# A change to a kernel

A Trainium2 kernel in raw Bass. Each change is traced through the code before it is run; then its result is given, and at the end why.

## The inputs

From the reference program:

~~~python
kernel_name = 'mk_prb_d2_jaxref_r4_2d0a06'
~~~

The reference program's inputs, by name, type and shape:

~~~text
L0_attn_seq_embeddings: float32 [8, 1024, 256]
L0_attn_in_proj_w: float32 [1024, 256]
L0_attn_conv_w: float32 [512, 1, 4]
L0_attn_conv_b: float32 [512]
L0_attn_x_proj_w: float32 [96, 512]
L0_attn_dt_proj_w: float32 [512, 64]
L0_attn_dt_proj_b: float32 [512]
L0_attn_A_log: float32 [512, 16]
L0_attn_D: float32 [512]
L0_attn_out_proj_w: float32 [256, 512]
L0_attn_ffn_w1: float32 [1024, 256]
L0_attn_ffn_b1: float32 [1024]
L0_attn_ffn_w2: float32 [256, 1024]
L0_attn_ffn_b2: float32 [256]
L0_ffn_scores: float32 [1024, 8]
L0_ffn_expert_weights: float32 [1024, 2]
L0_ffn_top_experts: int32 [1024, 2]
L0_ffn_w1: float32 [256, 2048]
L0_ffn_w2: float32 [2048, 256]
L1_attn_qkv_w: float32 [256, 768]
L1_attn_qkv_b: float32 [768]
L1_attn_w1_write: float32 [256, 64]
L1_attn_w2_write: float32 [256, 64]
L1_attn_w1_read: float32 [256, 64]
L1_attn_w2_read: float32 [256, 64]
L1_attn_memv_w: float32 [256, 256]
L1_attn_memv_b: float32 [256]
L1_attn_memg_w: float32 [256, 16]
L1_attn_memg_b: float32 [16]
L1_attn_mem_scale: float32 [16]
L1_attn_out_w: float32 [256, 256]
L1_attn_out_b: float32 [256]
L1_attn_J: float32 [6, 6]
L1_attn_decays: float32 [16]
L1_ffn_W1: float32 [1024, 256]
L1_ffn_b1: float32 [1024]
L1_ffn_W2: float32 [256, 1024]
L1_ffn_b2: float32 [256]
L1_ffn_scale: float32 []
~~~

## The kernel

This version passes the check below. Parts that the changes do not touch are left out, as marked.

~~~python
from contextlib import ExitStack
import concourse.bass as bass
from concourse import mybir
F32 = mybir.dt.float32
F32R = mybir.dt.float32r
BF16 = mybir.dt.bfloat16
ALU = mybir.AluOpType
ACT = mybir.ActivationFunctionType
AX_X = mybir.AxisListType.X
P = 128
B, S, D = 8, 1024, 256
NT = S // P
KD = D // P
HALF = 512
NC = S // HALF
TC = HALF // P
DI, NS, DTR, NCONV = 512, 16, 64, 4
MI = DI // P
FF = 1024
MF = FF // P
ME = 2048 // P
H, DH, NG = 16, 16, 8
VC = 2 * (DH + 1)
VW = 64
SLOTS = 3
VP = 32
VC1 = DH + 1
NPQ = 21
FCH = 3
FR = 7 * H
# ... lines 31 to 39 left out
    at, out = 0, {}
# ... lines 41 to 47 left out
def ring_plan(units, orders=None):
    plan, owner, turn = {}, {}, {"a": {}, "v": {}}
    for name, _, drainers in units if orders is None else ():
        for who in drainers:
# ... lines 52 to 54 left out
        for who, order in orders.items():
# ... lines 56 to 58 left out
    for n, (name, banks, drainers) in enumerate(units):
        need = {"a": 0, "v": 0}
        for bank in banks:
            for who, k in owner.get(bank, {}).items():
                need[who] = max(need[who], k)
        mine = {who: turn[who][name] for who in drainers}
        for bank in banks:
            owner[bank] = mine
        assert name not in plan
        plan[name] = (banks, n + 1, need, mine)
# ... lines 69 to 88 left out
MD = MI // ND
# ... lines 90 to 93 left out
DECAY_BANKS = (2, 3, 4, 5)
SIDE_BANKS = (6, 7)
MOE_BANKS = (2, 3, 4)
W_SLOTS = 6
# ... lines 98 to 141 left out
    at, out = 0.0, []
    for i in range(NH + 2):
        at = max(at, float(i * STEPS))
        for unit in side_units(i):
# ... lines 146 to 152 left out
def put(table, at, task, end=NH * STEPS):
# ... lines 154 to 209 left out
    for unit in prelude_units() + [u for u, _, _ in SIDE]:
# ... lines 211 to 217 left out
def max_chunks():
    return [(it, ch) for it in range(NT) for ch in range(it // TC + 1)]
def exp_chunks():
    return [(jt, ch) for ch in range(NC) for jt in range(TC * (ch + 1))]
def max_width(it, ch):
# ... lines 223 to 237 stand in the diff
        width = 2 * exp_width(jt, ch)
        if at + width > RING_COLS:
            at = 0
        need = max([n // 2 + 1 for n, (a, w, _) in enumerate(plan) if n >= len(plan) - 24 and a < at + width
                    and at < a + w], default=0)
        plan.append((at, width, need))
        at += width
    return plan
EXPS_AT = exps_plan()
# ... lines 247 to 421 stand in the diff
    ctx = ExitStack()
    with ctx:
        def sb(name, shape, dt=F32, where=ctx):
            return where.enter_context(nc.sbuf_tensor(name, shape, dt))
        def sem(name):
            return ctx.enter_context(nc.semaphore(name))
# ... lines 428 to 431 left out
        def place(at, *buffers):
# ... lines 433 to 460 left out
        xm1, delta1, du1, h0, _ = place(
            par1_at, ("xm1", [P, MI, HALF]), ("delta1", [P, MI, HALF]), ("du1", [P, MI, HALF]), ("h0", [P, MF, HALF]))
        yT, _ = place(raw_at, ("yT", [P, MI, HALF]))
        moe2, moe_h, _ = place(par1_at, ("moe2", [P, ME, D]), ("moe_h", [P, 3, HALF]))
        moe1, _ = place(par1_at + 3 * MI * HALF * 4, ("moe1", [P, KD, ME * P]))
        xm, delta, du, gate = (xm0, xm1), (delta0, delta1), (du0, du1), (gate0, gate1)
# ... lines 467 to 469 left out
        (w_l1, x_row, xn1, xT, ident_b, mask_b, ln1_stats, ln1_mv, ln1_rstd, l1_at) = place(
            arena_at, ("w_l1", [P, W_COLS - L0_COLS]), ("x_row", [P, NT, D]), ("xn1", [P, NT, D]),
            ("xT", [P, 2, KD, S + 1]), ("ident_b", [P, P], BF16), ("mask_b", [P, P], BF16),
            ("ln1_stats", [P, NT, 6]), ("ln1_mv", [P, NT, 2]), ("ln1_rstd", [P, NT]))
        assert arena_at + 4 * (W_COLS - L0_COLS) <= after_scan
        def weight(name, k=None):
            a, b = W_AT[name]
            v = w_l0[:, a:b] if b <= L0_COLS else w_l1[:, a - L0_COLS:b - L0_COLS]
# ... lines 478 to 492 stand in the diff
            ("feat_r", [P, TC, NPQ * H]), ("gsum", [FR, FCH, 1 + HALF]))
        linesT, jlines, _ = place(lines_at, ("linesT", [6 * H, HALF]), ("jlines", [P, TC, H, 6]))
        square, _ = place(lines_at, ("square", [P, TC, 2 * H, 6]))
        prod = xn1[0:FR, 0:FCH * HALF // D, :].rearrange("p a d -> p (a d)").rearrange("p (c n) -> p c n", c=FCH)
        g1, g2, h_at = place(body_at, ("g1", [P, KD, FF]), ("g2", [P, MF, D]))
        h1, _ = place(h_at, ("h1", [P, MF, HALF]))
        zT, _ = place(h_at, ("zT", [P, KD, S]))
        ps = ctx.enter_context(nc.psum_tensor("ps", [P, 8, 512], F32))
# ... lines 501 to 563 left out
        ring_filled = sem("ring_filled")
        drained_a = sem("drained_a")
        drained_v = sem("drained_v")
        xn_done = sem("xn_done")
# ... lines 568 to 573 stand in the diff
        outer_done = sem("outer_done")
        lines_read = sem("lines_read")
        lines_sq = sem("lines_sq")
        lines_sqrt = sem("lines_sqrt")
# ... lines 578 to 600 left out
        def claim(plan, unit):
            banks, _, need, _ = plan[unit]
# ... lines 603 to 607 left out
        def full(eng, plan, unit):
            banks, ready, _, _ = plan[unit]
            eng.wait_ge(ring_filled, ready)
            return ps[:, banks[0]:banks[-1] + 1, :].rearrange("p b n -> p (b n)")
        def drained(eng, plan, unit, who):
            eng.wait_ge(drained_a if who == "a" else drained_v, plan[unit][3][who])
# ... lines 614 to 633 left out
        def wide(ap, middle):
# ... lines 635 to 649 left out
        def _(sp):
# ... lines 651 to 697 left out
            sp.wait_ge(x_kept, 16 * B)
            end_round(sp, 1, leader=True)
            plan = L1_PLAN
            sp.wait_ge(setup1_p, 1)
            for task in SP_ORDER:
# ... lines 703 to 721 stand in the diff
                        for who in "av":
                            drained(sp, plan, ("qk", n // 4, i, NC - 1), who)
# ... lines 724 to 730 stand in the diff
                            j = 2 * (n % 4) + half
                            for r, part in enumerate(order):
                                src = hi if part == "h" else lo
                                row = 64 * half + DH * r
                                sp.dma_start(dst[row:row + DH, slot, :].bitcast(F32),
                                             src[DH * j:DH * (j + 1), :].bitcast(F32)).then_inc(signal[slot], 16)
                elif kind == "maxima":
                    for who in "av":
                        drained(sp, plan, ("mt", n), who)
                    for row, part in ((48, neg_hi), (49, neg_lo)):
                        sp.dma_start(qs[row:128:64, n % SLOTS, :].bitcast(F32).rearrange("h (i t) -> h i t", i=NT),
                                     part.bitcast(F32)).then_inc(neg_in[n % SLOTS], 16)
                elif kind == "resid":
                    if n:
                        sp.wait_ge(out_left, 16 * (NT // 2) * n)
                    sp.dma_start(x_row[:, :, :], resid[n + 1].rearrange("(t p) d -> p t d", p=P)).then_inc(resid_in, 16)
# ... lines 747 to 754 left out
        def _(pe):
            mm, tp = nc.tensor.matmul, nc.tensor.transpose
# ... lines 757 to 762 left out
            def side(unit):
                kind, j = unit[0], unit[1]
                bank = claim(L0_PLAN, unit)
                half = slice((j % NC) * HALF, (j % NC + 1) * HALF)
# ... lines 767 to 947 left out
            def dense(unit):
# ... lines 949 to 968 left out
                elif kind == "pb":
                    t, w = unit[2], weight("tb", KD)
                    for k in range(KD):
                        mm(bank[:, 0:D], xT[:, b % 2, k, tokens(t)], w[:, k, 0:D], start=(k == 0), stop=(k == KD - 1),
                           skip_group_check=True)
# ... lines 974 to 1000 left out
                elif kind == "zt":
                    c, k = unit[2:]
                    pe.wait_ge(z_done, NG * (b + 1))
                    for tt in range(TC):
                        last = tp(bank[:, tt * P:(tt + 1) * P], z[:, b % 2, TC * c + tt, k * P:(k + 1) * P], ident)
                elif kind == "wo":
                    w = weight("out", KD)
                    drained(pe, plan, ("zt", b, 2 * unit[2] // TC, KD - 1), "a")
                    for j in range(2):
                        t = 2 * unit[2] + j
                        for k in range(KD):
                            last = mm(bank[:, j * D:(j + 1) * D], zT[:, k, t * P:(t + 1) * P], w[:, k, :],
# ... lines 1013 to 1027 stand in the diff
                    for k in range(KD):
                        last = mm(bank, g1[:, k, m * P:(m + 1) * P], xT[:, b % 2, k, tokens(TC * c, HALF)],
                                  start=(k == 0), stop=(k == KD - 1))
                elif kind == "o":
                    c, tt = unit[2:]
                    drained(pe, plan, ("e2", b, MF // 2 - 1), "v")
                    pe.wait_ge(gelu1_done, NC * b + c + 1)
                    for m in range(MF):
                        last = mm(bank[:, 0:D], h1[:, m, tt * P:(tt + 1) * P], g2[:, m, :], start=(m == 0),
                                  stop=(m == MF - 1))
                last.then_inc(ring_filled, 1)
            for unit in PE_ORDER:
                if unit[0] in ("sm", "mt", "st", "pv", "ot"):
                    attend(unit)
# ... lines 1042 to 1045 left out
        def _(act):
            def f(out_, in_, func, **kw):
                return nc.scalar.activation(out_, in_, func, **kw)
# ... lines 1049 to 1056 left out
            def norm_tile(b, t):
                act.wait_ge(scale_done, b + 1)
                act.wait_ge(offset_done, b + 1)
                f(x_row0[:, t, :], x_row0[:, t, :], ACT.Identity, scale=ln_rstd[:, t:t + 1],
                  bias=ln_shift[:, t:t + 1]).then_inc(norm_done, 1)
# ... lines 1062 to 1152 left out
            banks = len(DECAY_BANKS)
            for k in range(NH * STEPS):
# ... lines 1155 to 1166 left out
                f(state_bank(k), delta[j % 2][:, e * MD + d, :], ACT.Exp,
                  scale=neg_a[:, (e * MD + d) * NS + n:(e * MD + d) * NS + n + 1]).then_inc(decay_done, 1)
# ... lines 1169 to 1175 left out
            for task in ACT_ORDER:
                kind, n = task[0], task[1]
                if kind == "st":
                    both = full(act, plan, task).rearrange("p (i n) -> p i n", i=2)[:, :, 0:exp_width(*task[2:])]
                    at, width, used = EXPS_AT[EXP_AT[task[1:]]]
                    if used:
                        act.wait_ge(pt_read, used)
                    f(exps[:, at:at + width].rearrange("p (i n) -> p i n", i=2), both, ACT.Exp,
                      scale=float(DH) ** -0.5).then_inc(drained_a, 1)
                elif kind == "mt":
                    bank = full(act, plan, task)
                    if n:
                        act.wait_ge(neg_in[(n - 1) % SLOTS], 32 * ((n - 1) // SLOTS + 1))
                    f(neg_hi, bank[0:2 * NT, 0:P], ACT.Copy, scale=-1.0).then_inc(drained_a, 1)
                elif kind == "turn":
                    ch = task[2]
                    act.wait_ge(pt_read, UNITS // 2 * n + (TC // 2 if ch == 0 else UNITS // 2))
                    if n and ch == 0:
                        full(act, plan, ("ot", n - 1))
                    f(oT[:, ch * HALF:(ch + 1) * HALF], ps[:, PV_BANK, :], ACT.Copy).then_inc(oT_done, 1)
# ... lines 1196 to 1201 stand in the diff
                elif kind == "qk":
                    i, c = task[2:]
                    bank = full(act, plan, task)
                    for g in range(4 * n - SLOTS, 4 * n) if n and i + c == 0 else ():
                        act.wait_ge(q_in[g % SLOTS], loads(g, True))
                        act.wait_ge(k_in[g % SLOTS], loads(g, False))
                    col = 2 * i + n % 2
                    f((q_hi, k_hi)[i][:, c * HALF:(c + 1) * HALF], bank, ACT.Identity,
                      bias=param("qkb")[:, col:col + 1]).then_inc(drained_a, 1)
# ... lines 1211 to 1245 left out
        def _(dve):
# ... lines 1247 to 1374 left out
            scale, rate = param("scale"), param("decay")[0:FR, :]
            by_head = "p (h d) -> p h d"
            def attend(e):
                kind, g = e[0], e[1]
                h = 2 * (g % NG)
                if kind == "sm":
                    it, ch = e[2:]
# ... lines 1382 to 1402 left out
            for task in DVE_ORDER:
# ... lines 1404 to 1406 left out
                elif kind == "stats":
                    dve.wait_ge(x_loaded, 16 * (b + 1))
                    for t in (2 * task[2], 2 * task[2] + 1):
                        V.bn_stats(ln1_stats[:, t, :], xn1[:, t, :]).then_inc(stats_seen, 1)
                elif kind == "spread":
# ... lines 1412 to 1415 left out
                    V.tensor_scalar(ln1_rstd[:, :], ln1_mv[:, :, 1], EPS, None, ALU.add).then_inc(ln_var, 1)
                elif kind == "inverse":
                    dve.wait_ge(ln_sqrt, b + 1)
                    link("v", V.reciprocal(ln1_rstd[:, :], ln1_rstd[:, :]))
                elif kind == "normal":
# ... lines 1421 to 1426 stand in the diff
                    drained(dve, plan, task, "a")
                    V.scalar_tensor_tensor((q_lo, k_lo)[i][:, half], bank, param("qkb")[:, col:col + 1],
                                           (q_hi, k_hi)[i][:, half].bitcast(F32), ALU.add, ALU.subtract)\
                        .then_inc(drained_v, 1)
                elif kind == "pa":
# ... lines 1432 to 1435 left out
                    V.tensor_tensor(into[:, :, 0:DH], bank[:, 0:D].rearrange(by_head, h=H),
                                    param("vb").rearrange(by_head, h=H), ALU.add).then_inc(vals_done, 1)
                    V.tensor_tensor(gate_in[:, t, :], bank[:, 448:464], param("mgb"), ALU.add).then_inc(drained_v, 1)
# ... lines 1439 to 1467 left out
                elif kind == "fw":
# ... lines 1469 to 1473 left out
                        V.tensor_copy(gsum[:, ch, 0:1], gsum[:, ch, HALF:HALF + 1]).then_inc(gsum_set, 1)
                    dve.wait_ge(gsum_set, (b * NC + c) * FCH + ch + 1)
                    V.tensor_tensor_scan(gsum[:, ch, 1:], rate.broadcast_to([FR, HALF]), bank[0:FR, :],
                                         gsum[:, ch, 0:1], ALU.mult, ALU.add).then_inc(drained_v, 1)
                elif kind == "fr":
# ... lines 1479 to 1485 stand in the diff
                        .then_inc(drained_v, 1)
                elif kind == "ms":
                    tiles = slice(TC * task[2], TC * (task[2] + 1))
                    V.tensor_tensor(mem_in[:, tiles, :],
                                    full(dve, plan, task)[:, 0:TC * H].rearrange("p (t h) -> p t h", t=TC),
                                    wide(param("mscale"), TC), ALU.mult).then_inc(drained_v, 1)
                elif kind == "gate":
                    c = task[2]
                    tiles = slice(TC * c, TC * (c + 1))
                    dve.wait_ge(sig_done, NC * b + c + 1)
                    link("v", V.tensor_scalar(mem_in[:, tiles, :], mem_in[:, tiles, :], 1.0, None, ALU.add))
                    link("v", V.scalar_tensor_tensor(mem_in[:, tiles, :], gate_in[:, tiles, :], 1.0, mem_in[:, tiles, :],
                                                     ALU.add, ALU.mult))
                    link("v", V.reciprocal(mem_in[:, tiles, :], mem_in[:, tiles, :]))
                    link("v", V.tensor_reduce(gate8[:, tiles], mem_in[:, tiles, :], AX_X, ALU.add))
                    link("v", V.tensor_scalar(gate8[:, tiles], gate8[:, tiles], 1.0 / H, None, ALU.mult))
                    for t in range(TC * c, TC * (c + 1)):
                        last = V.tensor_scalar(z[:, b % 2, t, :], z[:, b % 2, t, :], gate8[:, t:t + 1], None, ALU.mult)
                    last.then_inc(gates_read, 1)
                elif kind == "e1":
                    k, c = task[2:]
                    half = slice(c * HALF, (c + 1) * HALF)
                    V.scalar_tensor_tensor(g1[:, k, half], full(dve, plan, task), scale, weight("g1", KD)[:, k, half],
                                           ALU.mult, ALU.add).then_inc(drained_v, 1)
                elif kind == "e2":
                    q = slice(2 * task[2], 2 * task[2] + 2)
                    V.scalar_tensor_tensor(g2[:, q, :], full(dve, plan, task).rearrange("p (k n) -> p k n", k=2), scale,
                                           weight("g2", MF)[:, q, :], ALU.mult, ALU.add).then_inc(drained_v, 1)
                elif kind == "bias":
                    dve.wait_ge(resid_in, 16 * (b + 1))
                    V.tensor_tensor(x_row[:, :, :], x_row[:, :, :], wide(param("outb"), NT), ALU.add).then_inc(biased, 1)
                elif kind == "o":
                    t = TC * task[2] + task[3]
                    bank = full(dve, plan, task)
                    dve.wait_ge(biased, b + 1)
                    V.tensor_tensor(x_row[:, t, :], bank[:, 0:D], x_row[:, t, :], ALU.add).then_inc(drained_v, 1)
                elif kind == "wo":
# ... lines 1523 to 1526 left out
                    V.tensor_tensor(both, bank.rearrange("p (t d) -> p t d", t=2), both, ALU.add).then_inc(drained_v, 1)
            end_round(dve, 2)
        @block.gpsimd
        def _(pool):
            G = nc.gpsimd
            def row_task(task):
                kind, j, i = task
                if kind == "du":
# ... lines 1535 to 1538 left out
                    pair = slice(i * MD, (i + 1) * MD)
# ... lines 1540 to 1576 left out
            for task in POOL_ORDER:
                kind, n = task[0], task[1]
                if kind == "select":
                    jt, ch = task[2:]
                    width = exp_width(jt, ch)
# ... lines 1582 to 1688 left out
    resid = nc.dram_tensor("resid", (B + 1, S, D), F32, kind="Internal").ap()
# ... lines 1690 to 1692 left out
~~~

## The check

Each version is built for the chip and then run in the instruction-level simulator with its race detector on. The run must end, and the outputs must be finite and agree with the reference within bounds. A version can fail by a data race, a semaphore race, a deadlock, NaN or inf, wrong values, a read of memory that it has not written, or a refusal by the build. The simulator fills memory that was never written with NaN and refuses most reads of bytes that still belong to an earlier tile. The race detector takes semaphore waits and drains, with what follows from them, as order. Queue order serves between TensorE's matmuls and transposes, except in the row-tile case below; on another engine it does not order a compute instruction's write after an earlier compute instruction's read, whatever the distance. It also counts as data races, when nothing orders them, two engines on one PSUM bank and 32-partition quadrant, reads included; two matmuls from different row tiles of one tiling mode into one bank and quadrant; and two Pool instructions in which different Q7 cores both read or both write the same 16 partitions, the cores being counted from each operand's start partition. A wait on an engine's compute instruction covers its earlier compute instructions. Most reads of SBUF or PSUM bytes last written under another tensor's name are refused, padding included.

## Change 1, to the kernel above

~~~diff
--- before.py
+++ after.py
@@ -223,15 +223,11 @@
     return min(HALF, (it + 1) * P - ch * HALF)
 def exp_width(jt, ch):
     return min(HALF, (ch + 1) * HALF - jt * P)
-MAX_LEAD = 16
-PV_LAG = 2
 UNITS = len(exp_chunks())
 ROW = NG * UNITS
 PAIRS = B * NG
 RING_COLS = 4 * S + HALF
 EXPS = [(g, jt, ch) for g in range(PAIRS) for jt, ch in exp_chunks()]
-PE_SHARE = 1.4
-TICK = 2.5
 def exps_plan():
     plan, at = [], 0
     for _, jt, ch in EXPS:
@@ -247,175 +243,215 @@
 EXP_AT = {e: n for n, e in enumerate(EXPS)}
 def last_exp(g):
     return ("st", g, NT - 1, NC - 1)
-def attention_times():
-    out = []
-    for g in range(PAIRS):
-        for k, (it, ch) in enumerate(max_chunks()):
-            out.append((g * UNITS + k - MAX_LEAD, ("sm", g, it, ch)))
-        out.append((g * UNITS + UNITS - 1 - MAX_LEAD + 2.25, ("mt", g)))
-        for k, (jt, ch) in enumerate(exp_chunks()):
-            u = g * UNITS + k
-            out.append((u + 0.5, ("st", g, jt, ch)))
-            if jt % 2:
-                out.append((u + PV_LAG + 0.75, ("pv", g, jt, ch)))
-        out.append((g * UNITS + UNITS - 1 + PV_LAG + 3.1, ("ot", g)))
-    return out
-def dense_units():
-    out = []
-    def add(name, cost, floor, *after):
-        out.append((name, cost, floor, after))
-    for b in range(B + 1):
-        first = b * ROW
-        if b:
-            for c in range(NC):
-                for k in range(KD):
-                    add(("zt", b - 1, c, k), 0.44, first + 8.0, *((("ms", b, NC - 1), 0),) if b < B else ())
-            for i in range(NT // 2):
-                add(("wo", b - 1, i), 1.72, first + 8.0, (("zt", b - 1, NC - 1, KD - 1), 0.9))
-        if b == B:
-            break
+WIDE_BANKS = ([4, 5], [6, 7])
+DENSE_BANKS = ([0], [1], [3])
+PV_BANK = 2
+SCORES = {P: 0.26, 2 * P: 0.32, 3 * P: 0.37, HALF: 0.43}
+LENGTH = {"xt": 0.55, "qk": 1.8, "pa": 1.6, "pb": 1.35, "lt": 0.5, "jw": 0.6, "fw": 0.5, "fr": 0.5, "ms": 2.2,
+          "zt": 0.55, "wo": 1.8, "e1": 0.35, "e2": 0.7, "f1": 1.85, "o": 3.55}
+EMPTY_A = {"xt": 0.61, "qk": 0.69, "pa": 0.55, "pb": 0.24, "lt": 0.6, "jw": 0.49, "zt": 0.6, "f1": 0.69, "mt": 0.27}
+EMPTY_V = {"qk": 0.75, "pa": 0.6, "pb": 0.43, "fw": 1.42, "fr": 0.75, "ms": 0.22, "e1": 0.75, "e2": 0.75, "o": 0.42,
+           "wo": 0.68, "mt": 0.28, "ot": 1.1}
+LEAD = 16
+LAG = 3
+SPANS = {"early": (-40, -26), "late": (-28, 4), "second": (12, 20), "mlp": (16, 90), "close": (8, 16)}
+def layer1_tasks():
+    tasks, before, place = {}, {}, {}
+    def add(engine, unit, length, tick, *after, late=0.06):
+        kind = (engine, unit[0])
+        tasks[(engine,) + unit] = (length, tick, [a for a in after + (before.get(kind),) if a], late)
+        before[kind] = (engine,) + unit
+    def spread(units, first, span):
+        total, at = sum(LENGTH[u[0]] for u in units), 0.0
+        for u in units:
+            place[u] = first + span[0] + (span[1] - span[0]) * at / total
+            at += LENGTH[u[0]]
+    def dense(unit, *after, a=(), v=()):
+        kind = unit[0]
+        add("p", unit, LENGTH[kind], place[unit], *after)
+        if kind in EMPTY_A:
+            add("a", unit, EMPTY_A[kind], place[unit], ("p",) + unit, *a)
+        if kind in EMPTY_V:
+            add("v", unit, EMPTY_V[kind], place[unit], (("a" if kind == "qk" else "p"),) + unit, *v)
+    def tiles(*kind):
+        return [kind + (c, k) for c in range(NC) for k in range(KD)]
+    def project(n):
         for i in range(2):
             for c in range(NC):
-                add(("qk", 2 * b + 1, i, c), 1.72, first + 13.5)
+                a = [("s", "stack", g) for g in range(max(0, 4 * n - SLOTS), 4 * n)] if i + c == 0 else []
+                dense(("qk", n, i, c), ("a", "xt", n // 2, c, KD - 1), a=a)
+        for g in range(4 * n, 4 * n + 4):
+            add("s", ("stack", g), 8.8, g * UNITS - LEAD - 8, ("v", "qk", n, 1, NC - 1),
+                ("p",) + last_exp(g - SLOTS) if g >= SLOTS else None, late=2.6)
+    def pair(g):
+        b, first = g // NG, g * UNITS
+        for n, (it, ch) in enumerate(max_chunks()):
+            unit, width = ("sm", g, it, ch), max_width(it, ch)
+            add("p", unit, SCORES[width] + (0.2 if it // TC == ch else 0), first + n - LEAD,
+                ("s", "stack", g) if n == 0 else None)
+            add("v", unit, 0.18 + width / 492, first + n - LEAD, ("p",) + unit)
+        place["mt", g] = first + UNITS - LEAD
+        add("p", ("mt", g), 0.27, place["mt", g], ("v", "sm", g, NT - 1, NC - 1))
+        add("a", ("mt", g), EMPTY_A["mt"], place["mt", g], ("p", "mt", g), ("s", "maxima", g - 1) if g else None)
+        add("v", ("mt", g), EMPTY_V["mt"], place["mt", g], ("a", "mt", g))
+        add("s", ("maxima", g), 1.2, place["mt", g], ("v", "mt", g), late=2.0)
+        for n, (jt, ch) in enumerate(exp_chunks()):
+            unit, width, tick, lag = ("st", g, jt, ch), exp_width(jt, ch), first + n, first + n + LAG
+            used = EXPS_AT[EXP_AT[unit[1:]]][2]
+            add("p", unit, SCORES[width], tick, ("s", "maxima", g))
+            add("a", unit, 0.17 + width / 602, tick, ("p",) + unit, ("p", "pv") + EXPS[2 * used - 1] if used else None)
+            last = ("a",) + unit
+            if jt // TC == ch:
+                last = ("g", "select") + unit[1:]
+                add("g", ("select",) + unit[1:], 0.41, tick, ("a",) + unit)
+            if jt % 2:
+                turned = ("a", "turn") + ((g, 0) if ch else (g - 1, NC - 1))
+                add("p", ("pv",) + unit[1:], 0.08 + (exp_width(jt - 1, ch) + width) / 1180, lag, ("a",) + unit, last,
+                    ("v", "pa", b, jt), turned if jt == 1 and g + ch else None)
+            if jt == TC * (ch + 1) - 1:
+                add("a", ("turn", g, ch), 0.6, lag, ("p", "pv") + unit[1:], ("p", "ot", g - 1) if g and not ch else None)
+        add("p", ("ot", g), 0.9, first + UNITS + LAG, ("a", "turn", g, NC - 1))
+        add("v", ("ot", g), EMPTY_V["ot"], first + UNITS + LAG, ("p", "ot", g), ("g", "join", g - 1) if g else None)
+        add("g", ("join", g), 1.35, first + UNITS + LAG, ("v", "ot", g), ("v", "gate", b, NC - 1))
+    for b in range(B):
+        first = b * ROW
+        spread(tiles("xt", b) + [("qk", 2 * b, i, c) for i in range(2) for c in range(NC)], first, SPANS["early"])
+        spread([u for c in range(NC) for u in
+                [(kind, b, t) for t in range(TC * c, TC * (c + 1)) for kind in ("pa", "pb")] + [("lt", b, c), ("jw", b, c)]
+                + [(kind, b, c, ch) for ch in range(FCH) for kind in ("fw", "fr")] + [("ms", b, c)]],
+               first, SPANS["late"])
+        spread([("qk", 2 * b + 1, i, c) for i in range(2) for c in range(NC)], first, SPANS["second"])
+        spread([("e1", b, k, c) for k in range(KD) for c in range(NC)] + [("e2", b, q) for q in range(MF // 2)]
+               + [u for c in range(NC) for u in [("f1", b, c, m) for m in range(MF)] + [("o", b, c, t) for t in range(TC)]],
+               first, SPANS["mlp"])
+        spread(tiles("zt", b) + [("wo", b, i) for i in range(NT // 2)], first + ROW, SPANS["close"])
+    for b in range(B):
+        start = place["xt", b, 0, 0]
+        add("s", ("fetch", b), 0.6, start - 20, ("p", "ms", b - 1, NC - 1) if b else None, late=6.0)
+        for i in range(NT // 2):
+            add("v", ("stats", b, i), 0.9, start - 18, ("s", "fetch", b))
+        add("v", ("spread", b), 1.5, start - 14, ("v", "stats", b, NT // 2 - 1))
+        add("a", ("deviation", b), 2.8, start - 13, ("v", "spread", b))
+        add("v", ("inverse", b), 0.25, start - 12, ("a", "deviation", b))
+        for i in range(NT // 2):
+            add("v", ("normal", b, i), 0.9, start - 11, ("v", "inverse", b))
+        add("a", ("split", b), 0.33, start - 10, ("v", "normal", b, 0), ("s", "rows", b - 1, 1) if b else None)
+        add("v", ("split", b), 0.33, start - 9, ("a", "split", b))
+        for i in range(2):
+            add("s", ("rows", b, i), 3.8, start - 8, ("v", "split", b), ("p", "e2", b - 1, MF // 2 - 1) if b else None,
+                late=3.0)
+        for c, k in [u[2:] for u in tiles("xt", b)]:
+            dense(("xt", b, c, k), ("v", "normal", b, 2 * c + 1), ("p", "f1", b - 2, NC - 1, MF - 1) if b > 1 else None)
+        project(2 * b)
+        project(2 * b + 1)
+        for c in range(NC):
+            for t in range(TC * c, TC * (c + 1)):
+                n = NT * b + t
+                dense(("pa", b, t), ("a", "xt", b, NC - 1, KD - 1), ("p", "o", b - 1, NC - 1, TC - 1) if b else None,
+                      ("v", "gate", b - 1, NC - 1) if b else None, ("p", "zt", b - 2, NC - 1, KD - 1) if b > 1 else None,
+                      a=[("g", "outer", (n - TC) // NT, (n - TC) % NT)] if n >= TC else [])
+                dense(("pb", b, t), ("p", "pa", b, t))
+                add("g", ("outer", b, t), 1.1, place["pb", b, t], ("a", "pb", b, t),
+                    ("v", "lines", (n - 2) // NT, (n - 2) % NT) if n >= 2 else None)
+                add("v", ("lines", b, t), 1.1, place["pb", b, t], ("g", "outer", b, t))
+            at, n = place["lt", b, c], NC * b + c - 1
+            add("v", ("square", b, c), 1.92, at, ("v", "lines", b, TC * c + TC - 1),
+                ("g", "feat_w", n // NC, n % NC) if n >= 0 else None)
+            add("a", ("length", b, c), 2.9, at, ("v", "square", b, c))
+            add("v", ("unit", b, c), 2.65, at, ("a", "length", b, c))
+            dense(("lt", b, c), ("v", "unit", b, c))
+            dense(("jw", b, c), ("a", "lt", b, c))
+            free = ("p", "fr", b, c - 1, FCH - 1) if c else None
+            add("g", ("feat_r", b, c), 4.4, at, ("v", "unit", b, c), free)
+            add("g", ("feat_w", b, c), 4.4, at, ("a", "jw", b, c), free)
+            for ch in range(FCH):
+                dense(("fw", b, c, ch), ("g", "feat_w", b, c))
+                dense(("fr", b, c, ch), ("g", "feat_r", b, c), ("p", "fw", b, c, ch),
+                      v=[("v", "fw", b, c, ch), ("v", "split", b)] + ([("p", "ms", b, c - 1)] if c else []))
+            dense(("ms", b, c), ("v", "fr", b, c, FCH - 1))
+            add("a", ("logistic", b, c), 0.5, place["ms", b, c], ("v", "ms", b, c))
+            add("v", ("gate", b, c), 2.9, place["ms", b, c], ("a", "logistic", b, c), ("v", "pb", b, TC * c + TC - 1))
         for k in range(KD):
             for c in range(NC):
-                add(("e1", b, k, c), 0.86, first + 14.0, (("ms", b, NC - 1), 2.5))
-        for m in range(MF):
-            add(("f1", b, 0, m), 1.72, first + 16.0, (("e1", b, KD - 1, NC - 1), 0.9))
+                dense(("e1", b, k, c), ("s", "rows", b, 1), ("p", "ms", b, NC - 1))
         for q in range(MF // 2):
-            add(("e2", b, q), 0.86, first + 16.0, (("e1", b, KD - 1, NC - 1), 0))
+            dense(("e2", b, q), ("s", "rows", b, 1), ("p", "ms", b, NC - 1))
+        at = place["e1", b, 0, 0]
+        add("s", ("resid", b), 0.6, at - 10, ("s", "store", b - 1, NT // 2 - 1) if b else None, late=5.0)
+        add("v", ("bias", b), 2.3, at, ("s", "resid", b))
         for c in range(NC):
-            if c:
-                for m in range(MF):
-                    add(("f1", b, c, m), 1.72, first + 16.0, (("o", b, c - 1, TC - 1), 0))
-            for tt in range(TC):
-                add(("o", b, c, tt), 3.44, first + 16.0, (("f1", b, c, MF - 1), 3.6), (("e2", b, MF // 2 - 1), 0.9))
-    return [unit for b in range(B) for unit in before_row(b)] + out
-def before_row(b):
-    first, out = b * ROW, []
-    for c in range(NC):
-        for k in range(KD):
-            out.append((("xt", b, c, k), 0.44, first - 36.0, ()))
-    for i in range(2):
-        for c in range(NC):
-            out.append((("qk", 2 * b, i, c), 1.72, first - 31.0, ((("xt", b, c, KD - 1), 0.8),)))
-    for c in range(NC):
-        last = ("pb", b, TC * (c + 1) - 1)
-        out.append((("lt", b, c), 0.44, first - 30.0, ((last, 3.6),)))
-        out.append((("jw", b, c), 0.5, first - 30.0, ((("lt", b, c), 0.8),)))
-        for ch in range(FCH):
-            out.append((("fw", b, c, ch), 0.3, first - 30.0, ((("jw", b, c), 3.8),)))
-            out.append((("fr", b, c, ch), 0.3, first - 30.0, ((("jw", b, c), 3.8),)))
-        out.append((("ms", b, c), 2.7, first - 30.0, ((("fr", b, c, FCH - 1), 1.6),)))
-    for c in range(NC):
-        for t in range(TC * c, TC * (c + 1)):
-            after = ((("xt", b, NC - 1, KD - 1), 0.8),) + (((("o", b - 1, NC - 1, TC - 1), 0),) if b else ())
-            out.append((("pa", b, t), 1.56, first - 28.0, after))
-            out.append((("pb", b, t), 1.08, first - 28.0, after))
+            for m in range(MF):
+                dense(("f1", b, c, m), ("v", "e1", b, KD - 1, NC - 1), ("p", "o", b, 0, TC - 1) if c else
+                      ("p", "wo", b - 1, NT // 2 - 1) if b else None)
+            add("a", ("gelu", b, c), 6.2, place["o", b, c, 0] - 1, ("a", "f1", b, c, MF - 1))
+            for t in range(TC):
+                dense(("o", b, c, t), ("a", "gelu", b, c), ("v", "e2", b, MF // 2 - 1), v=[("v", "bias", b)])
+        for c, k in [u[2:] for u in tiles("zt", b)]:
+            dense(("zt", b, c, k), ("g", "join", NG * b + NG - 1), ("p", "o", b, NC - 1, TC - 1),
+                  ("p", "ms", b + 1, NC - 1) if b + 1 < B else None)
+        for i in range(NT // 2):
+            dense(("wo", b, i), ("a", "zt", b, i // 2, KD - 1), v=[("v", "o", b, i // 2, i % 2 * 2 + 1)])
+            add("s", ("store", b, i), 0.6, place["wo", b, i], ("v", "wo", b, i), late=3.0)
+    for g in range(PAIRS):
+        pair(g)
+    return tasks
+def layer1_orders():
+    tasks = layer1_tasks()
+    pools = {"wide": [[0.0, banks] for banks in WIDE_BANKS], "dense": [[0.0, banks] for banks in DENSE_BANKS]}
+    missing, followers, ready, empties, needs = {}, {name: [] for name in tasks}, {}, {}, {}
+    for name in tasks:
+        if name[0] == "p" and name[1] != "pv":
+            empties[name[1:]] = [who for who in "av" if (who,) + name[1:] in tasks]
+            mine = [name] + [(who,) + name[1:] for who in "av"]
+            needs[name] = {a for who in empties[name[1:]] for a in tasks[(who,) + name[1:]][2] if a not in mine}
+            needs[name] -= set(tasks[name][2])
+    for name, (_, _, after, _) in tasks.items():
+        all_of = set(after) | needs.get(name, set())
+        missing[name], ready[name] = len(all_of), 0.0
+        for a in all_of:
+            followers[a].append(name)
+    open_tasks = {e: {n for n in tasks if n[0] == e and not missing[n]} for e in "pavgs"}
+    free, orders, banks, held = {e: 0.0 for e in "pavgs"}, {e: [] for e in "pavgs"}, {}, {}
+    for _ in tasks:
+        best = None
+        for e in "pavgs":
+            for name in open_tasks[e]:
+                start = max(ready[name], free[e])
+                if name in needs:
+                    start = max(start, min(at for at, _ in pools["wide" if name[1] in ("sm", "st", "ot") else "dense"]))
+                choice = (start, tasks[name][1], name)
+                if best is None or choice[:2] < best[:2]:
+                    best = choice
+        start, _, name = best
+        length, _, _, late = tasks[name]
+        end, e, unit = start + length, name[0], name[1:]
+        open_tasks[e].discard(name)
+        free[e] = end
+        orders[e].append(unit)
+        if name in needs:
+            held[unit] = min(pools["wide" if unit[0] in ("sm", "st", "ot") else "dense"], key=lambda pool: pool[0])
+            held[unit][0] = float("inf")
+            banks[unit] = held[unit][1]
+        elif e in "av" and unit in held:
+            empties[unit].remove(e)
+            if not empties[unit]:
+                held.pop(unit)[0] = end + 0.06
+        for one in followers[name]:
+            felt = end + (late if one[0] != e or e == "s" else 0.0)
+            ready[one] = max(ready[one], felt - (tasks[one][0] if name in needs.get(one, ()) else 0.0))
+            missing[one] -= 1
+            if not missing[one]:
+                open_tasks[one[0]].add(one)
+    return orders, banks, max(free.values())
+L1_ORDERS, L1_BANKS, L1_END = layer1_orders()
+PE_ORDER, ACT_ORDER, DVE_ORDER, POOL_ORDER, SP_ORDER = [L1_ORDERS[e] for e in "pavgs"]
+def layer1_units():
+    out = []
+    for unit in PE_ORDER:
+        if unit in L1_BANKS:
+            out.append((unit, L1_BANKS[unit], "".join(who for who, order in (("a", ACT_SET), ("v", DVE_SET)) if unit in order)))
     return out
-def dense_times():
-    left, done, now = dense_units(), {}, -40.0
-    while left:
-        best, soonest = None, None
-        for unit in left:
-            name, cost, floor, after = unit
-            if any(one not in done for one, _ in after):
-                continue
-            ready = max([floor] + [done[one][1] + lag for one, lag in after])
-            if ready <= now:
-                best = unit
-                break
-            if soonest is None or ready < soonest:
-                soonest = ready
-        if best is None:
-            now = soonest
-            continue
-        left.remove(best)
-        done[best[0]] = (now, now + best[1] / TICK)
-        now += best[1] / PE_SHARE
-    return done
-DENSE = dense_times()
-DENSE_DRAINS = {"xt": "a", "qk": "av", "pa": "av", "pb": "av", "lt": "a", "jw": "a", "fw": "v", "fr": "v", "ms": "v",
-                "zt": "a", "wo": "v", "e1": "v", "e2": "v", "f1": "a", "o": "v"}
-def ends(*name):
-    return DENSE[name][1]
-def engine_orders():
-    pe, act, dve, pool, sp = [], [], [], [], []
-    for at, unit in attention_times():
-        kind = unit[0]
-        pe.append((at, unit))
-        if kind == "sm":
-            dve.append((at + 0.35, unit))
-        elif kind == "mt":
-            act.append((at + 0.3, unit))
-            dve.append((at + 0.6, unit))
-            sp.append((at + 0.9, ("maxima", unit[1])))
-        elif kind == "st":
-            act.append((at + 0.35, unit))
-            if unit[2] // TC == unit[3]:
-                pool.append((at + 0.8, ("select",) + unit[1:]))
-        elif kind == "pv":
-            if unit[2] == TC * (unit[3] + 1) - 1:
-                act.append((at + 0.9, ("turn", unit[1], unit[3])))
-        elif kind == "ot":
-            dve.append((at + 0.4, unit))
-            pool.append((max(at + 1.2, ends("ms", unit[1] // NG, NC - 1) + 2.4), ("join", unit[1])))
-    for g in range(PAIRS):
-        sp.append((g * UNITS - 23.0, ("stack", g)))
-    for unit, (at, end) in DENSE.items():
-        pe.append((at, unit))
-        who = DENSE_DRAINS[unit[0]]
-        if "a" in who:
-            act.append((end + 0.3, unit))
-        if "v" in who:
-            dve.append((end + (0.8 if "a" in who else 0.4), unit))
-    for b in range(B):
-        first = b * ROW
-        sp.append((first - 62.0, ("fetch", b)))
-        for i in range(NT // 2):
-            dve.append((first - 53.0 + i, ("stats", b, i)))
-            dve.append((first - 47.0 + i, ("normal", b, i)))
-        dve.append((first - 49.0, ("spread", b)))
-        act.append((first - 48.6, ("deviation", b)))
-        dve.append((first - 48.2, ("inverse", b)))
-        sp.append((first - 42.0, ("rows", b)))
-        for t in range(NT):
-            end = ends("pb", b, t)
-            pool.append((end + 0.8, ("outer", b, t)))
-            dve.append((end + 1.5, ("lines", b, t)))
-        for c in range(NC):
-            end = ends("pb", b, TC * (c + 1) - 1)
-            dve.append((end + 1.7, ("square", b, c)))
-            act.append((end + 2.1, ("length", b, c)))
-            dve.append((end + 2.5, ("unit", b, c)))
-            pool.append((end + 3.2, ("feat_r", b, c)))
-            pool.append((ends("jw", b, c) + 0.8, ("feat_w", b, c)))
-            end = ends("ms", b, c)
-            act.append((end + 0.8, ("logistic", b, c)))
-            dve.append((end + 1.2, ("gate", b, c)))
-            act.append((ends("f1", b, c, MF - 1) + 0.7, ("gelu", b, c)))
-        for i in range(NT // 2):
-            sp.append((ends("wo", b, i) + 1.0, ("store", b, i)))
-        loaded = ends("wo", b - 1, NT // 2 - 1) + 1.5 if b else -12.0
-        sp.append((loaded, ("resid", b)))
-        dve.append((loaded + 3.0, ("bias", b)))
-        assert loaded + 3.0 < ends("o", b, 0, 0)
-    return [[unit for _, unit in sorted(one, key=lambda x: x[0])] for one in (pe, act, dve, pool, sp)]
-PE_ORDER, ACT_ORDER, DVE_ORDER, POOL_ORDER, SP_ORDER = engine_orders()
-WIDE_BANKS = [[4, 5], [6, 7]]
-DENSE_BANKS = (0, 1, 3)
-PV_BANK = 2
-def layer1_units():
-    who = {"sm": "v", "st": "a", "ot": "v", "mt": "av"}
-    out, wide, dense = [], 0, 0
-    for unit in PE_ORDER:
-        if unit[0] in ("sm", "st", "ot"):
-            out.append((unit, WIDE_BANKS[wide % len(WIDE_BANKS)], who[unit[0]]))
-            wide += 1
-        elif unit[0] != "pv":
-            out.append((unit, [DENSE_BANKS[dense % len(DENSE_BANKS)]], who.get(unit[0]) or DENSE_DRAINS[unit[0]]))
-            dense += 1
-    return out
+ACT_SET, DVE_SET = set(ACT_ORDER), set(DVE_ORDER)
 L0_PLAN = ring_plan(layer0_units())
 L1_PLAN = ring_plan(layer1_units(), {"a": ACT_ORDER, "v": DVE_ORDER})
 def build(nc, x_in, w_in, p_in, moe1_in, moe2_in, resid, out):
@@ -478,15 +514,14 @@
             return v if k is None else v.rearrange("p (k n) -> p k n", k=k)
         (vals, z, rows, rden, total, smax, smax2, gate_in, mem_in, gate8, qs, ks, q_hi, q_lo, k_hi, k_lo, exps, oT,
          body_at) = place(
-            l1_at, ("vals", [P, 2, NT * H * VC1 + VP - VC1]), ("z", [P, 2, NT, D]), ("rows", [P, S + 2 * D], F32R),
+            l1_at, ("vals", [P, 2, NT * H * VC1 + VP - VC1]), ("z", [P, 2, NT, D]), ("rows", [P, 5, D], F32R),
             ("rden", [P, NT, 2]), ("total", [P, NT, 2, VC1]), ("smax", [P, H, NT]),
             ("smax2", [P, 2, NT - TC, NC]), ("gate_in", [P, NT, H]), ("mem_in", [P, NT, H]), ("gate8", [P, NT]),
             ("qs", [P, SLOTS, S], F32R), ("ks", [P, SLOTS, S], F32R), ("q_hi", [P, S], F32R), ("q_lo", [P, S], F32R),
             ("k_hi", [P, S], F32R), ("k_lo", [P, S], F32R), ("exps", [P, RING_COLS]), ("oT", [P, S]))
-        even, odd, odd_hi = (rows[0:8, 0:S].bitcast(F32), rows[0:8, S:S + D].bitcast(F32),
-                             rows[0:8, S + D:].bitcast(F32))
-        neg_hi, neg_lo = rows[32:32 + 2 * NT, 0:P], rows[32:32 + 2 * NT, P:2 * P]
-        zero_rows = rows[64:66, 0:S]
+        split_hi, split_lo = rows[0:2 * NT + 2, 0, :], rows[96:98 + 2 * NT, 0, :]
+        neg_hi, neg_lo = rows[32:32 + 2 * NT, 0, 0:P], rows[32:32 + 2 * NT, 0, P:]
+        zero_rows = rows[80:82, 0, :]
         pt1, pt2, outer, lines, norm, feat_w, feat_r, gsum, lines_at = place(
             body_at, ("pt1", [P, TC, 2 * 4 * H]), ("pt2", [P, TC, 2 * 4 * H]), ("outer", [P, 2, 2 * H, 4, 4]),
             ("lines", [P, 2, TC, 2 * H, 6]), ("norm", [P, TC * 2 * H]), ("feat_w", [P, TC, NPQ * H]),
@@ -568,6 +603,7 @@
         ln_var = sem("ln_var")
         ln_sqrt = sem("ln_sqrt")
         resid_in = sem("resid_in")
+        split_done = sem("split_done")
         h_read = sem("h_read")
         acc_read = sem("acc_read")
         rows_in = sem("rows_in")
@@ -703,19 +739,21 @@
                 kind, n = task[0], task[1]
                 if kind == "fetch":
                     if n:
-                        sp.wait_ge(rows_in, 160 * n)
+                        sp.wait_ge(split_done, 2 * n)
                         full(sp, plan, ("ms", n - 1, NC - 1))
                     sp.dma_start(xn1[:, :, :], resid[n + 1].rearrange("(t p) d -> p t d", p=P)).then_inc(x_loaded, 16)
                 elif kind == "rows":
-                    sp.wait_ge(xn_done, NT * n + 1)
+                    sp.wait_ge(split_done, 2 * (n + 1))
                     if n:
                         full(sp, plan, ("e2", n - 1, MF // 2 - 1))
                         full(sp, plan, ("e1", n - 1, KD - 1, NC - 1))
-                    for r in range(8):
-                        sp.dma_start(even[r:r + 1, (r % 4) * D:(r % 4 + 1) * D], xn1[1 + 2 * r:2 + 2 * r, 0, :])\
+                    i = task[2]
+                    for r, part in enumerate((split_hi, split_lo, split_hi)):
+                        sp.dma_start(rows[r:128:32, 1 + i, :].bitcast(F32), part[1 + 8 * i:9 + 8 * i:2, :].bitcast(F32))\
                           .then_inc(rows_in, 16)
-                    sp.dma_start(odd, xn1[2:18:2, 0, :]).then_inc(rows_in, 16)
-                    sp.dma_start(odd_hi[4:8, :], xn1[10:18:2, 0, :]).then_inc(rows_in, 16)
+                    for r, part in enumerate((split_hi, split_hi, split_lo)):
+                        sp.dma_start(rows[r:128:32, 3 + i, :].bitcast(F32), part[2 + 8 * i:10 + 8 * i:2, :].bitcast(F32))\
+                          .then_inc(rows_in, 16)
                 elif kind == "stack":
                     slot = n % SLOTS
                     for i in range(2):
@@ -724,7 +762,8 @@
                     if n >= SLOTS:
                         full(sp, plan, last_exp(n - SLOTS))
                         for row in (48, 112):
-                            sp.dma_start(qs[row:row + 2, slot, :].bitcast(F32), zero_rows.bitcast(F32))\
+                            sp.dma_start(qs[row:row + 2, slot, :].bitcast(F32).rearrange("p (i d) -> p i d", d=D),
+                                         zero_rows.bitcast(F32).unsqueeze(1).broadcast_to([2, S // D, D]))\
                               .then_inc(q_in[slot], 16)
                     for half in range(2):
                         for hi, lo, dst, signal, order in ((q_hi, q_lo, qs, q_in, "hhl"), (k_hi, k_lo, ks, k_in, "hlh")):
@@ -1013,15 +1052,18 @@
                                       start=(j == 0 and k == 0), stop=(j == 1 and k == KD - 1), skip_group_check=True)
                 elif kind == "e1":
                     k, c = unit[2:]
-                    pe.wait_ge(rows_in, 160 * (b + 1))
-                    last = mm(bank, odd[0:4, k * P:(k + 1) * P], even[0:4, c * HALF:(c + 1) * HALF],
-                              start=True, stop=True)
+                    pe.wait_ge(rows_in, 192 * (b + 1))
+                    for r in range(2):
+                        part = slice(32 * (2 * c + r), 32 * (2 * c + r) + 3)
+                        last = mm(bank[:, r * D:(r + 1) * D], rows[part, 3, k * P:(k + 1) * P], rows[part, 1, :],
+                                  start=True, stop=True, skip_group_check=True)
                 elif kind == "e2":
                     q = unit[2]
-                    by_c = even.rearrange("e (r i c) -> e c r i", r=4, c=4)
                     for j in range(2):
-                        last = mm(bank[:, j * D:(j + 1) * D].rearrange("p (r i) -> p r i", r=4),
-                                  odd_hi[:, j * P:(j + 1) * P], by_c[:, q], start=True, stop=True)
+                        for r in range(4):
+                            part, at = slice(32 * r, 32 * r + 3), j * D + r * D // 4
+                            last = mm(bank[:, at:at + D // 4], rows[part, 4, j * P:(j + 1) * P], rows[part, 2, q::4],
+                                      start=True, stop=True, skip_group_check=True)
                 elif kind == "f1":
                     c, m = unit[2:]
                     drained(pe, plan, ("e1", b, KD - 1, NC - 1), "v")
@@ -1196,6 +1238,11 @@
                 elif kind == "deviation":
                     act.wait_ge(ln_var, n + 1)
                     f(ln1_rstd[:, :], ln1_rstd[:, :], ACT.Sqrt).then_inc(ln_sqrt, 1)
+                elif kind == "split":
+                    act.wait_ge(xn_done, NT * n + 1)
+                    if n:
+                        act.wait_ge(rows_in, 192 * n)
+                    f(split_hi, xn1[0:2 * NT + 2, 0, :], ACT.Copy).then_inc(split_done, 1)
                 elif kind == "xt":
                     c, k = task[2:]
                     f(xT[:, n % 2, k, tokens(TC * c, HALF)], full(act, plan, task), ACT.Copy).then_inc(drained_a, 1)
@@ -1421,6 +1468,10 @@
                     for t in (2 * task[2], 2 * task[2] + 1):
                         V.tensor_scalar(xn1[:, t, :], xn1[:, t, :], ln1_mv[:, t, 0:1], ln1_rstd[:, t:t + 1],
                                         ALU.subtract, ALU.mult).then_inc(xn_done, 1)
+                elif kind == "split":
+                    dve.wait_ge(split_done, 2 * b + 1)
+                    V.scalar_tensor_tensor(split_lo, xn1[0:2 * NT + 2, 0, :], 1.0, split_hi.bitcast(F32), ALU.mult,
+                                           ALU.subtract).then_inc(split_done, 1)
                 elif kind == "qk":
                     i, c = task[2:]
                     bank, half, col = full(dve, plan, task), slice(c * HALF, (c + 1) * HALF), 2 * i + b % 2
@@ -1479,7 +1530,6 @@
                     c, ch = task[2:]
                     bank = full(dve, plan, task)
                     drained(dve, plan, ("fw", b, c, ch), "v")
-                    dve.wait_ge(rows_in, 160 * (b + 1))
                     if c:
                         full(dve, plan, ("ms", b, c - 1))
                     V.scalar_tensor_tensor(prod[:, ch, :], gsum[:, ch, 0:HALF], rate, bank[0:FR, :], ALU.mult, ALU.mult)\
~~~

### Trace

1. The hunks in order.
 - Constants: `MAX_LEAD`, `PV_LAG`, `PE_SHARE` and `TICK` go.
 - Orders: `attention_times`, `dense_units` and `engine_orders` give way to a list scheduler. It builds five engine orders and assigns wide banks [4,5], [6,7] and dense banks 0, 1, 3.
 - Buffers: `rows` becomes [P, 5, D] F32R, with `split_hi` on partitions 0-17, `neg_hi`/`neg_lo` on 32-47, `zero_rows` on 80-81 and `split_lo` on 96-113, all in slot 0.
 - `split_done` is a new semaphore.
 - SP: `fetch` and `rows` waits change, `rows` is split in two tasks of six DMAs, and the zero rows use a broadcast DMA.
 - PE: `e1` becomes two matmuls and `e2` eight, each on 3 partitions.
 - ACT and DVE: new `split` tasks. DVE `fr` loses its `rows_in` wait.

2. Scheduler. Each task enters an order only once its listed predecessors are placed, and a PE unit with a bank also awaits the predecessors of its drains. A bank returns to its pool when `empties[unit]` is empty. `ring_plan` receives the ACT and DVE orders and derives the owners from them. For `e1` the drainer is "v" (it is in `EMPTY_V`, not `EMPTY_A`), matching `V.scalar_tensor_tensor(g1[:, k, half], full(dve, plan, task)...`. For `qk` it is both. The printed lines show no cycle. The bodies of `claim` and the first half of `ring_plan` are partly left out, so this part rests on what is printed.

3. Row geometry: does the new layout hold the right operands? `rows` task i=0 writes `rows[r:128:32, 1, :]`, partitions r, 32+r, 64+r, 96+r, from `part[1:9:2]`, rows 1, 3, 5, 7. i=1 takes 9, 11, 13, 15. Slots 3 and 4 take 2..8 and 10..16. `split_hi` has 18 rows, so index 16 is inside. The three rows per block are (hi, lo, hi) against (hi, hi, lo), giving hi·hi + lo·hi + hi·lo. The old `even` was laid out one block of D columns per row, so block 2c+r of `e1` is one outer product. The new columns `r * D` within half c agree. For `e2` the old `by_c[:, q]` picks columns i*4+q, and `rows[part, 2, q::4]` picks the same 64, at j*D + 64r. Values are sound.

4. `rows_in` counts: each `rows` task has 3 + 3 DMAs of 16, so 96, and two tasks give 192 per row. `e1` waits `192 * (b + 1)`, and ACT `split` waits `192 * n` before overwriting `split_hi`. First trip 192, second 384. `e2` carries no `rows_in` wait of its own in print. PE order may put `e2` before `e1` only if the scheduler does so: both depend on `("s","rows",b,1)`, but `e2` could start ahead. Their ticks come from one `spread` with all `e1` first, so an `e1` at a lower tick normally wins equal starts. This is a possible weakness, not a shown one.

5. `split_done`: could different increments meet one wait? ACT adds one, DVE waits `2 * b + 1` and adds the second, SP waits `2 * (n + 1)`. ACT's next increment needs `rows_in` at 192(b+1), whose DMAs follow SP's wait on 2(b+1). The chain is strict, so the waits are unambiguous.

6. DVE `split`: out starts at partition 96, both inputs at 0. The two SBUF inputs share a quadrant, so the hang clause of the Trainium skill's VectorE page does not apply. `xn1` is later overwritten through `prod` by `fr`. The scheduler makes `fr` follow `("v","split",b)`, and `drained(dve, plan, ("fw", b, c, ch), "v")` waits on a DVE increment. That wait covers `split` if `split` precedes that `fw`. `split` sits nine ticks before the row's first `xt` and `fw` in the late span, which makes that the ordinary order.

7. `fetch` of row n waits `split_done >= 2 * n`, covering both `split` reads of `xn1`, and `full(sp, plan, ("ms", n - 1, NC - 1))` covers the later `prod` reads. The WAR on slots 1-4 of `rows` is closed by `full` on the last `e2` and last `e1` of row n-1.

8. `zero_rows` moves from partitions 64-65 to 80-81. Who writes it is left out. A compute write starting at 80 would be a question of operand legality, on which the Trainium skill does not say anything. No guess is made here.

9. Now the PE operands of `e1`. Old: one matmul on `odd[0:4]`, a single row tile. New, c=0: r=0 uses `slice(0, 3)` and writes `bank[:, 0:256]`; r=1 uses `slice(32, 35)` and writes `bank[:, 256:512]`. c=1: partitions 64-66 and 96-98. By the Trainium skill's TensorE page, the row tile comes from where the operands start in SBUF, at 0, 32, 64 or 96. With K=3 these are row groups 0 and 1 (or 2 and 3) of the same 32-row mode. The output starts at partition 0 with 128 columns of weights, so both cover all four quadrants of one bank.

10. Is anything ordering the two? Between them the loop has only `mm(...)`; the sole increment is `last.then_inc(ring_filled, 1)` after the second, and the wait `pe.wait_ge(rows_in, ...)` stands before the first. PE queue order serves except across row tiles of one tiling mode in one PSUM bank and quadrant. The PSUM page states that different row tiles may not access the same bank at once and that software must synchronise them; disjoint columns do not help, since collisions go by bank and quadrant. Each matmul streams 256 columns and the second can start while the first runs. `skip_group_check=True` concerns accumulation groups, not this.

11. `e2`: for each j, r = 0..3 use partitions 0, 32, 64, 96 with 64 columns each, all into one bank `bank[:, at:at + 64]`. Eight matmuls cycle through four row tiles with no wait, so seven neighbouring pairs have the same conflict. As a contrast, `sm` and `st` units own two banks, and their drains read them as `i=2` halves.

12. Weighing. The conflict in `e1` occurs in row 0 and on every schedule, because the two matmuls are adjacent within one unit. The order of `e2` before `e1` and the partition-80 start are only possible, and the latter rests on unseen lines. If the latter were refused it would come before the run, but nothing printed shows a compute write there. The forecast is a data race: two row tiles writing one PSUM bank and quadrant in `e1` or `e2`.

Verdict before the run: it fails with a data race (chance of passing: 10 in 100).

### Result

The version failed with a data race.

~~~text
PsumBankConflict: PSUM bank conflict (core 0): PE WRITE(ps) and the earlier PE WRITE(ps) both use PSUM bank 0, partitions 0-31, and nothing orders them: the earlier instruction is PE instruction #6907 and engine PE is only synchronized with PE instructions through #6884. PSUM collision: two Tensor Engine matmuls from different row tiles (stationary operands at SBUF partitions 0 and 32, tiling mode 32x128) write the same PSUM bank quadrant (partitions 0-127 and 0-127) without ordering. The PE array runs different row tiles of one tiling mode concurrently; on trn2 this is NRT error 1004 (PSUM_COLLISION) at 4 or more fp32 columns per matmul and silently wrong sums at 1-2 columns.
Prior Instruction I-13509 :  PE Matmult wait:S[rows_in]>=192 out=[dt.float32@ps_set:[[4096, 128], [1, 256]]] in=[dt.float32r@rows_96_set+256:[[1280, 3], [1, 256]], dt.float32r@rows_96_set+768:[[1280, 3], [1, 128]]] start_tensor_calc=True stop_tensor_calc=True tile_size=(32, 128) tile_position=(0, 0) 
Current Instruction I-13510 :  PE Matmult out=[dt.float32@ps_set+256:[[4096, 128], [1, 256]]] in=[dt.float32r@rows_96_set+41216:[[1280, 3], [1, 256]], dt.float32r@rows_96_set+41728:[[1280, 3], [1, 128]]] start_tensor_calc=True stop_tensor_calc=True tile_size=(32, 128) tile_position=(32, 0)  update:S[ring_filled]++1
~~~

## Trying a fix

Steps 9 to 11 found it. I-13509 and I-13510 are the two `e1` matmuls of PSUM bank 0, from partitions 0 and 32. The eight in `e2` repeat the slip. Repair: one row tile per bank, with the drains regrouped; no extra waits.

~~~diff
--- before.py
+++ after.py
@@ -1054,13 +1054,13 @@
                     k, c = unit[2:]
                     pe.wait_ge(rows_in, 192 * (b + 1))
-                    for r in range(2):
-                        part = slice(32 * (2 * c + r), 32 * (2 * c + r) + 3)
-                        last = mm(bank[:, r * D:(r + 1) * D], rows[part, 3, k * P:(k + 1) * P], rows[part, 1, :],
+                    part = slice(32 * (2 * c + k), 32 * (2 * c + k) + 3)
+                    for j in range(KD):
+                        last = mm(bank[:, j * D:(j + 1) * D], rows[part, 3, j * P:(j + 1) * P], rows[part, 1, :],
                                   start=True, stop=True, skip_group_check=True)
                 elif kind == "e2":
-                    q = unit[2]
+                    part = slice(32 * unit[2], 32 * unit[2] + 3)
                     for j in range(2):
-                        for r in range(4):
-                            part, at = slice(32 * r, 32 * r + 3), j * D + r * D // 4
+                        for q in range(4):
+                            at = (2 * q + j) * D // 4
                             last = mm(bank[:, at:at + D // 4], rows[part, 4, j * P:(j + 1) * P], rows[part, 2, q::4],
                                       start=True, stop=True, skip_group_check=True)
@@ -1555,11 +1555,11 @@
                 elif kind == "e1":
                     k, c = task[2:]
-                    half = slice(c * HALF, (c + 1) * HALF)
-                    V.scalar_tensor_tensor(g1[:, k, half], full(dve, plan, task), scale, weight("g1", KD)[:, k, half],
-                                           ALU.mult, ALU.add).then_inc(drained_v, 1)
+                    cols = slice((2 * c + k) * D, (2 * c + k + 1) * D)
+                    V.scalar_tensor_tensor(g1[:, :, cols], full(dve, plan, task).rearrange("p (k n) -> p k n", k=KD), scale,
+                                           weight("g1", KD)[:, :, cols], ALU.mult, ALU.add).then_inc(drained_v, 1)
                 elif kind == "e2":
-                    q = slice(2 * task[2], 2 * task[2] + 2)
-                    V.scalar_tensor_tensor(g2[:, q, :], full(dve, plan, task).rearrange("p (k n) -> p k n", k=2), scale,
-                                           weight("g2", MF)[:, q, :], ALU.mult, ALU.add).then_inc(drained_v, 1)
+                    cols = slice(task[2] * D // 4, (task[2] + 1) * D // 4)
+                    V.scalar_tensor_tensor(g2[:, :, cols], full(dve, plan, task).rearrange("p (m n) -> p m n", m=MF), scale,
+                                           weight("g2", MF)[:, :, cols], ALU.mult, ALU.add).then_inc(drained_v, 1)
                 elif kind == "bias":
                     dve.wait_ge(resid_in, 16 * (b + 1))
~~~

Each `e1` unit now stays on one of four row tiles and fills 2 × 256 columns; each `e2` unit does so with 8 × 64. Both fill exactly 512, and unit counts and increments stand. `f1` and `o` wait for the last drain, which covers the regrouped slices. The risks are a mistaken column map and a second fault behind this one, perhaps in the new scheduler's order; a pass is still likelier. Chance of passing: 77 in 100.

The patched version passed the check.

The run confirms that the patched version passes the check; it was not run on a chip. The patch cures the fault: each `e1` or `e2` unit keeps to one row tile, and no wait is added. It gives up only the old meaning of the unit indices: `k, c` and `q` now number row blocks. Message and run did not test the `e2` hunk alone, so it is not proven separately. "One row tile per bank" holds per unit. Reuse of a bank by a later unit on another row tile rests on `claim`, whose body is partly left out.

## Why change 1 failed

The rule comes from the check's text and the PSUM page: TensorE queue order does not separate different row tiles of one tiling mode, and two of them may not write one bank and quadrant together. In the kernel before the change, `odd[0:4]` with `even[0:4]`, and `odd_hi` with `by_c`, stayed on one row tile, which protected the shared bank. A chip would be harmed: the PSUM page measures error 1004 at 4 or more columns.

The trace in hindsight. The forecast before the run was right, and steps 9 and 10 decided it. No run reported the `e2` conflict of step 11; the patched version removes it too. Step 4's doubt can be closed: beside earlier units of their own kind, the first `e1` and the first `e2` of a row name the same two predecessors, so their starts tie and the lower tick puts `e1`, with its `rows_in` wait, first. The patched `e2` also prints no wait of its own, but `PE_ORDER` is fixed when the kernel is built, so the order that the race detector passed is the one a chip would get. Step 8 rested on a left-out writer of `zero_rows`; the build accepted it, since the run reached the matmuls. Step 2 rested partly on the left-out body of `claim`.

To carry over. When a change spreads matmul operands over partitions 0, 32, 64 and 96, check that no two matmuls from different row tiles of one tiling mode, neighbours or not, write one PSUM bank and quadrant without a wait or an explicit drain that orders them, even at disjoint columns.
